# A trailing phase that issues indirect row gathers in several shapes, dtypes and index layouts

A Trainium2 kernel in raw Bass, reviewed for correctness before it was run.

## The reference

~~~python
import numpy as np
import jax
import jax.numpy as jnp
def _softmax(x, axis=-1):
    return jax.nn.softmax(x, axis=axis)
def _gelu(x):
    return jax.nn.gelu(x, approximate=True)
def _silu(x):
    return jax.nn.silu(x)
def _sigmoid(x):
    return jax.nn.sigmoid(x)
def _layernorm(x, axis=-1, eps=1e-05):
    m = jnp.mean(x, axis=axis, keepdims=True)
    v = jnp.var(x, axis=axis, keepdims=True)
    return (x - m) / jnp.sqrt(v + eps)
def _scatter_add(tgt, idx, src, axis=0):
    return tgt.at[idx].add(src)
def _segment_sum(src, seg, n):
    return jax.ops.segment_sum(src, seg, n)
kernel_name = 'mk_gnn_resnorm_d2_gnn_r8_4a3870'
def setup_inputs(seed: int=0):
    np.random.seed(seed)
    _w = jnp.asarray
    def _rec_inputs():
        import jax
        import jax.numpy as jnp
        _gk = jax.random.key(seed)
        x = -0.000202 + 1 * jax.random.normal(jax.random.fold_in(_gk, 1), (12500, 64), jnp.float32)
        src = jax.random.randint(jax.random.fold_in(_gk, 2), (200000,), 0, 12500, jnp.int32)
        dst = jnp.minimum((12500 * jax.random.uniform(jax.random.fold_in(_gk, 3), (200000,)) ** 2.0).astype(jnp.int32), 99999)
        _o = jnp.argsort(dst, stable=True)
        src = src[_o]
        dst = dst[_o]
        edge_attr_32 = 0.000102155 + 1.00015 * jax.random.normal(jax.random.fold_in(_gk, 13), (200000, 32), jnp.float32)
        edge_type_8 = jax.random.randint(jax.random.fold_in(_gk, 15), (200000,), 0, 8, jnp.int32)
        return (x, src, dst, edge_attr_32, edge_type_8)
    x, src, dst, edge_attr_32, edge_type_8 = _rec_inputs()
    def _L0_gnn_setup():
        import jax, jax.numpy as jnp
        import numpy as np
        N_NODES = 12500
        N_EDGES = 125000
        N_GRAPHS = 16
        D_NODE = 64
        D_EDGE = 32
        D_GLOB = 32
        OUT_DIM = 64
        IN1 = 2 * D_NODE + D_EDGE + D_GLOB
        IN2 = D_NODE + OUT_DIM + D_GLOB
        key = jax.random.key(seed)
        ks = jax.random.split(key, 9)
        x = jax.random.normal(ks[0], (N_NODES, D_NODE), dtype=jnp.float32)
        edge_index = jax.random.randint(ks[1], (2, N_EDGES), 0, N_NODES, dtype=jnp.int64 if jax.config.jax_enable_x64 else jnp.int32)
        edge_attr = jax.random.normal(ks[2], (N_EDGES, D_EDGE), dtype=jnp.float32)
        u = jax.random.normal(ks[3], (N_GRAPHS, D_GLOB), dtype=jnp.float32)
        batch = jnp.sort(jax.random.randint(ks[4], (N_NODES,), 0, N_GRAPHS))
        W1 = jax.random.normal(ks[5], (IN1, OUT_DIM), dtype=jnp.float32) / np.sqrt(IN1)
        b1 = jnp.zeros((OUT_DIM,), dtype=jnp.float32)
        W2 = jax.random.normal(ks[6], (IN2, OUT_DIM), dtype=jnp.float32) / np.sqrt(IN2)
        b2 = jnp.zeros((OUT_DIM,), dtype=jnp.float32)
        return {'x': x, 'edge_index': edge_index, 'edge_attr': edge_attr, 'u': u, 'batch': batch, 'W1': W1, 'b1': b1, 'W2': W2, 'b2': b2}
    _L0_gnn_all = _L0_gnn_setup()
    _L0_gnn_in = {k: v for k, v in _L0_gnn_all.items() if k in ('u', 'W1', 'b1', 'W2', 'b2')}
    del _L0_gnn_all
    def _L1_gnn_setup():
        import jax, jax.numpy as jnp
        import numpy as np
        N_NODES = 6250
        N_EDGES = 100000
        IN_DIM = 64
        OUT_DIM = 64
        NUM_RELS = 8
        key = jax.random.key(seed)
        k1, k2, k3, k4, k5, k6 = jax.random.split(key, 6)
        h = jax.random.normal(k1, (N_NODES, IN_DIM), dtype=jnp.float32)
        fc_weight = jax.random.normal(k2, (NUM_RELS, IN_DIM, OUT_DIM), dtype=jnp.float32) * 0.1
        attn_weight = jax.random.normal(k3, (NUM_RELS, 2 * OUT_DIM, 1), dtype=jnp.float32) * 0.1
        src = jax.random.randint(k4, (N_EDGES,), 0, N_NODES, dtype=jnp.int32)
        dst = jax.random.randint(k5, (N_EDGES,), 0, N_NODES, dtype=jnp.int32)
        etype = jax.random.randint(k6, (N_EDGES,), 0, NUM_RELS, dtype=jnp.int32)
        return {'h': h, 'fc_weight': fc_weight, 'attn_weight': attn_weight, 'src': src, 'dst': dst, 'etype': etype}
    _L1_gnn_all = _L1_gnn_setup()
    _L1_gnn_in = {k: v for k, v in _L1_gnn_all.items() if k in ('fc_weight', 'attn_weight')}
    del _L1_gnn_all
    return {'x': x, 'src': src, 'dst': dst, 'edge_attr_32': edge_attr_32, 'edge_type_8': edge_type_8, 'L0_gnn_u': _L0_gnn_in['u'], 'L0_gnn_W1': _L0_gnn_in['W1'], 'L0_gnn_b1': _L0_gnn_in['b1'], 'L0_gnn_W2': _L0_gnn_in['W2'], 'L0_gnn_b2': _L0_gnn_in['b2'], 'L1_gnn_fc_weight': _L1_gnn_in['fc_weight'], 'L1_gnn_attn_weight': _L1_gnn_in['attn_weight']}
def reference(x, src, dst, edge_attr_32, edge_type_8, L0_gnn_u, L0_gnn_W1, L0_gnn_b1, L0_gnn_W2, L0_gnn_b2, L1_gnn_fc_weight, L1_gnn_attn_weight):
    import jax
    import jax.numpy as jnp
    def _L0_gnn_ref(x, edge_index, edge_attr, u, batch, W1, b1, W2, b2):
        import jax, jax.numpy as jnp
        import numpy as np
        N_NODES = 12500
        N_EDGES = 125000
        N_GRAPHS = 16
        D_NODE = 64
        D_EDGE = 32
        D_GLOB = 32
        OUT_DIM = 64
        IN1 = 2 * D_NODE + D_EDGE + D_GLOB
        IN2 = D_NODE + OUT_DIM + D_GLOB
        src = edge_index[0]
        dst = edge_index[1]
        u_per_node = u[batch]
        all_feat = jnp.concatenate([x[dst], x[src], edge_attr, u_per_node[dst]], axis=-1)
        msg = jax.nn.relu(all_feat @ W1 + b1)
        agg = jax.ops.segment_sum(msg, dst, num_segments=x.shape[0])
        node_in = jnp.concatenate([x, agg, u_per_node], axis=-1)
        return jax.nn.relu(node_in @ W2 + b2)
    def _L1_gnn_ref(h, fc_weight, attn_weight, src, dst, etype):
        import jax, jax.numpy as jnp
        import numpy as np
        N_NODES = 6250
        N_EDGES = 100000
        IN_DIM = 64
        OUT_DIM = 64
        NUM_RELS = 8
        N = h.shape[0]
        Z = jnp.einsum('ni,rio->nro', h, fc_weight)
        z_s = Z[src, etype]
        z_d = Z[dst, etype]
        aw = attn_weight[etype, :, 0]
        z2 = jnp.concatenate([z_s, z_d], axis=1)
        e = jax.nn.relu(jnp.sum(z2 * aw, axis=1))
        m = jax.ops.segment_max(e, dst, num_segments=N)
        ex = jnp.exp(e - m[dst])
        denom = jax.ops.segment_sum(ex, dst, num_segments=N)
        alpha = ex / denom[dst]
        h_out = jax.ops.segment_sum(alpha[:, None] * z_s, dst, num_segments=N)
        return h_out
    edge_index = jnp.stack([src, dst])
    batch0 = jnp.zeros((12500,), jnp.int32)
    x = _layernorm(x + _L0_gnn_ref(x, edge_index, edge_attr_32, L0_gnn_u, batch0, L0_gnn_W1, L0_gnn_b1, L0_gnn_W2, L0_gnn_b2), axis=-1)
    x = _layernorm(x + _L1_gnn_ref(x, L1_gnn_fc_weight, L1_gnn_attn_weight, src, dst, edge_type_8), axis=-1)
    return x
_drawn_inputs = setup_inputs
def setup_inputs(seed=0):
    import zlib
    import numpy as np
    out = dict(_drawn_inputs(seed))
    spreads = {'L0_gnn_b1': (0.0, 0.1), 'L0_gnn_b2': (0.0, 0.276)}
    factors = {}
    for name, (base, spread) in spreads.items():
        noise = np.random.default_rng([zlib.crc32(name.encode()), seed]).standard_normal(out[name].shape)
        drawn = base * np.exp(spread * noise) if base else spread * noise
        out[name] = jnp.asarray(drawn.astype(out[name].dtype))
    for name, factor in factors.items():
        out[name] = (out[name] * factor).astype(out[name].dtype)
    return out
~~~

## The kernel before

This version passed the check below.

Parts that the change does not touch are left out, as marked.

~~~python
import concourse.bass as bass
from concourse import mybir
from contextlib import ExitStack
import collections
F32 = mybir.dt.float32
BF16 = mybir.dt.bfloat16
I32 = mybir.dt.int32
ALU = mybir.AluOpType
ACT = mybir.ActivationFunctionType
AXX = mybir.AxisListType.X
P = 128
N = 12500
D = 64
DE = 32
R = 8
E = 200000
NB = -(-N // P)
NP = NB * P
NT = -(-E // P)
O = 8
TO = -(-NT // O)
EP = TO * O * P
NTP = TO * O
SO = -(-(NT + NB - 1) // (4 * O)) * 4
NS = SO * O
SC = NS // P
RT = 23
G = 4
WX = 4
PER = P // O
RING = RT * O
ZW = D + 3
DST_PAD = 16000
EPS = 1e-5
Q = 4
BEHIND = (O - 1 + NB - 1) // O
# ... lines 37 to 46 left out
def bank(ctx, nc, name, shape, dtype=F32):
    t = ctx.enter_context(nc.psum_tensor(name, [P, 512 if dtype is F32 else 1024], dtype))
# ... lines 49 to 53 left out
NQ = NB // 2
QC = 7
CHUNKS = [(q, q + QC) for q in range(0, NQ, QC)]
SCP = SC * P
# ... lines 58 to 80 left out
def phase_inputs(nc, A):
    with ExitStack() as ctx:
        sem = lambda n: ctx.enter_context(nc.semaphore(n))
        sb = lambda n, s, d: ctx.enter_context(nc.sbuf_tensor(n, s, d))
# ... lines 85 to 95 left out
        PART = [(0, 4), (4, QC)]
# ... lines 97 to 107 left out
        def _(e):
# ... lines 109 to 111 left out
            for i, (q0, q1) in enumerate(CHUNKS):
                e.dma_start(xTB[:, q0:q1, :], A.xTB_in[:, q0:q1, :]).then_inc(A.s_xc[i], 16)
                if i == 0:
                    e.dma_start(A.dstN, overlapped(A.dst_in)).then_inc(s_dst, 16)
            e.dma_start(A.idx0[:, :], A.srcT_in).then_inc(s_idx, 16)
            for i, (q0, q1) in enumerate(CHUNKS):
                e.wait_ge(s_be, i + 1)
# ... lines 119 to 123 left out
            e.wait_ge(s_w, 16 * 16)
            e.wait_ge(s_bd, 16 * len(CHUNKS))
        @block.gpsimd
        def _(e):
# ... lines 128 to 185 left out
        def _(e):
# ... lines 187 to 206 left out
            moved(2)
            e.tensor_reduce(out=cnt[:, :], in_=gt[:, :, :].rearrange("p c k -> p (c k)"), axis=AXX, op=ALU.add).then_inc(s_cnt, 1)
            moved(3)
            done(e.tensor_copy(ti[:, :], A.kcol[:, :]))
# ... lines 211 to 229 left out
def phase_order(nc, A):
    with ExitStack() as ctx:
        sem = lambda n: ctx.enter_context(nc.semaphore(n))
        sb = lambda n, s, d: ctx.enter_context(nc.sbuf_tensor(n, s, d))
# ... lines 234 to 259 left out
        def _(e):
            bad = descends(e, A, "or_sp")
            with e.If(bad > 0):
                for to, of in zip(cols, (A.dst_in, A.src_in, A.typ_in)):
                    e.dma_start(to[:, :], of[0:EP].rearrange("(p c) -> p c", p=P)).then_inc(s_ld, 16)
                eav = A.ea_in.rearrange("(p t) f -> p t f", p=P)
                with e.Fori(0, NTP) as t:
                    e.dma_start(ea[:, :], eav[:, bass.ds(t, 1), :]).then_inc(s_ea, 16)
                    for k in range(5):
                        e.wait_ge(s_sc[k], 16 * t + 16)
                    e.sem_inc(s_ef, 1)
                for to, of in ((A.dst_s, A.dst_in), (A.typ_s, A.typ_in)):
                    e.dma_start(to[EP:SCP * P], of[EP:SCP * P]).then_inc(s_pad, 16)
                e.dma_start(A.dst_s[SCP * P:SCP * P + 1].unsqueeze(0), A.dst_in[SCP * P:SCP * P + 1].unsqueeze(0)).then_inc(s_pad, 16)
                e.wait_ge(s_pad, 48)
# ... lines 275 to 277 left out
                e.dma_start(A.typT, A.typT_s).then_inc(s_back, 16)
                e.dma_start(A.idx0[:, :], A.srcT_s).then_inc(s_back, 16)
                e.wait_ge(s_back, 64)
                egv = A.ea_s.rearrange("(t p) f -> p t f", p=P)
                with e.Fori(0, TO) as t:
                    e.dma_start(eg[:, :, :], egv[:, bass.ds(t * O, O), :]).then_inc(s_eg, 16)
                    take(e, s_et)
                    for i in range(O // 2):
                        r = slice(i % 2 * 2 * DE, (i % 2 + 1) * 2 * DE)
                        e.dma_start(A.eaT_s[bass.ds(t + 1, 1), :, i, :].rearrange("a f k -> (a f) k"), et[r, i // 2, :]).then_inc(s_es, 16)
                    take(e, s_es, 64)
        @block.gpsimd
        def _(e):
            bad = descends(e, A, "or_pool")
            with e.If(bad > 0):
# ... lines 293 to 296 left out
                with e.Fori(0, NTP) as t:
                    take(e, s_pos)
                    for k, (col, to, at) in enumerate(((0, flat(A.dst_s), posi), (1, A.srcT_s.rearrange("p (t z) -> (p t) z", z=1), posT),
# ... lines 300 to 302 left out
                        e.indirect_dma_start(out=to, in_=src, in_offset=None,
                                             out_offset=bass.IndirectOffsetOnAxis(ap=at[:, 0:1], axis=0)).then_inc(s_sc[k], 16)
        @block.vector
        def _(e):
# ... lines 307 to 368 left out
ECHO = 8
def echoes(e, ping, echo, first):
    for n in range(len(range(first, NT, 4))):
        e.wait_ge(ping, n + 1).then_inc(echo, 1)
        for k in range(ECHO - 1):
            e.sem_inc(echo, 1)
def gathers(e, A, ring, table, idx, s_g, landed, used, summed, ping=None, echo=None, first=NT, free={}):
    tiles = lambda s: min(NT - s * O, O)
    def counted(s):
        e.wait_ge(s_g[s % len(s_g)], 16 * sum(tiles(i) for i in range(s % len(s_g), s + 1, len(s_g))))
        e.sem_inc(landed, 1)
    for t in range(NT):
# ... lines 381 to 389 left out
        e.indirect_dma_start(out=ring[:, place(t), :], out_offset=None, in_=table[:, :],
                             in_offset=bass.IndirectOffsetOnAxis(ap=idx[:, t:t + 1], axis=0)).then_inc(s_g[s % len(s_g)], 16)
        if j % 4 == 0 and t >= first:
            e.sem_inc(ping, 1)
# ... lines 394 to 401 left out
def phase_layer0(nc, A):
    QE, QO = 2, 3
    EARLY = 10 * O
    H = O // 2
    with ExitStack() as ctx:
        sem = lambda n: ctx.enter_context(nc.semaphore(n))
        sb = lambda n, s, d: ctx.enter_context(nc.sbuf_tensor(n, s, d))
        pb = lambda n, s: bank(ctx, nc, n, s)
        ring = sb("ring0", [P, RING, D], F32)
        OH = sb("oh0", [P, QO, O, P], F32)
        OHT = sb("oht0", [P, 2, O, P], BF16)
# ... lines 413 to 426 left out
        pM = ctx.enter_context(nc.psum_tensor("p0_m", [P, 4, 512], F32))
# ... lines 428 to 433 left out
        pI = ctx.enter_context(nc.psum_tensor("p0_i", [P, 512], F32))
# ... lines 435 to 446 left out
        S = {n: sem("l0_" + n) for n in names}
# ... lines 448 to 451 left out
        T = {n: sem("t_" + n) for n in ("dve count before middle low high typ val sq sel tab d0 rows rowt rowi table dh dl lt yt ys "
# ... lines 453 to 455 left out
        def _(e):
            for i, (q0, q1) in enumerate(CHUNKS):
                e.dma_start(xTA[:, q0:q1, :], A.xTA_in[:, q0:q1, :]).then_inc(A.s_xc[i], 16)
            e.wait_ge(T["rowi"], 1)
            e.dma_start(A.rows_d, rowi).then_inc(T["table"], 16)
            e.wait_ge(T["dh"], SC)
            e.dma_start(A.drow_d.rearrange("(c p) k -> p c k", p=P), A.dstH).then_inc(T["drow"], 16)
            e.wait_ge(T["table"], 16)
            e.dma_start(A.brow[0:1, :].rearrange("a (c k) -> a c k", k=P), A.rows_d[:, 0:P].unsqueeze(0)).then_inc(T["table"], 16)
            e.dma_start(wrow[0:1, :, :].rearrange("a (c s) w -> a c (s w)", c=SC), A.rows_d[:, 2 * P:3 * P].unsqueeze(0)).then_inc(T["table"], 16)
            e.dma_start(xrow[0:1, :, :].rearrange("a (c s) w -> a c (s w)", c=SC), A.rows_d[:, 3 * P:].unsqueeze(0)).then_inc(T["table"], 16)
            e.wait_ge(T["ix"], 1)
            e.dma_start(A.ix1_d, A.typT).then_inc(T["typd"], 16)
            e.wait_ge(T["ys"], 4)
            e.dma_start(A.typ_d, A.typS).then_inc(T["typd"], 16)
            e.wait_ge(T["drow"], 16)
            e.wait_ge(T["table"], 64)
            rows_loaded(e, A, drow, s_dr, S["oht"], 0)
            echoes(e, S["ping"], S["echo"], EARLY)
# ... lines 475 to 478 left out
        def _(e):
# ... lines 480 to 523 left out
            e.wait_ge(T["typd"], 32)
            e.wait_ge(T["table"], 64)
            e.activation(A.acc0, A.ones[:, 0:D].unsqueeze(1).to_broadcast([P, NB + 1, D]), ACT.Copy, scale=0.0).then_inc(T["zero"], 1)
            treg = e.alloc_register("l0at")
            def attributes(s, of):
# ... lines 529 to 531 left out
                t = e.snap(treg, min_val=1, max_val=TO)
                e.dma_start(eaT[0:2 * DE, s % QE, :, :], of[bass.ds(t, 1), :, :, :].rearrange("a f i k -> (a f) i k")).then_inc(s_ea[s % QE], 16)
            def relus(of):
                for s in range(QE):
# ... lines 536 to 552 left out
        def _(e):
# ... lines 554 to 589 left out
            for m in range(SC):
                if m == 12:
                    e.wait_ge(T["rows"], 1)
                last = chosen(pD(m), m, lambda c, own: [(picks(c, own), A.lowH[:, c, :]), (picks(c, own), A.blkH[:, c, :])])
                if m % 4 == 3 or m == SC - 1:
# ... lines 595 to 617 left out
            multiplied(6)
            e.wait_ge(T["parts"], len(CHUNKS))
            e.wait_ge(T["table"], 64)
            e.wait_ge(T["dl"], 2)
            e.wait_ge(T["ys"], 4)
# ... lines 623 to 646 left out
        def _(e):
# ... lines 648 to 688 left out
            for c in range(SC):
                e.wait_ge(T["sq"], c + 1)
                e.tensor_scalar(out=A.sel[:, c, :], in0=A.sq[:, c % 4, :], scalar1=h2[:, c:c + 1], scalar2=None, op0=ALU.is_lt).then_inc(T["sel"], 1)
            e.tensor_scalar(out=A.blkH, in0=A.blkN, scalar1=float(P), scalar2=None, op0=ALU.mult).then_inc(T["high"], 1)
            e.wait_ge(T["tab"], 1)
            e.tensor_copy(rowsf[:, 1, :], tab[:, :, 0])
# ... lines 695 to 701 left out
            for m in range(SC):
                e.wait_ge(T["d0"], m // 4 + 1)
                e.tensor_scalar(out=A.dstH[:, m, :], in0=pD(m), scalar1=nb128[:, m:m + 1], scalar2=None, op0=ALU.add).then_inc(T["dh"], 1)
            e.wait_ge(T["rowt"], 1)
            by = lambda v: v.rearrange("p (s j) -> p s j", j=O)
# ... lines 707 to 731 left out
            e.wait_ge(T["dl"], 2)
            e.wait_ge(T["table"], 64)
            e.tensor_copy(iota, A.iota[:, 0:P]).then_inc(s_io, 1)
            def onehots(s):
# ... lines 736 to 740 left out
                e.wait_ge(s_dr[s // G % 2], 16 * (s // G // 2 + 1))
                e.tensor_scalar(out=OHT[:, s % 2, :, :], in0=drow[:, s // G % 2, s % G, :, :], scalar1=A.kcol[:, 0:1], scalar2=None,
                                op0=ALU.is_equal).then_inc(S["oht"], 1)
            def summed(s, j):
# ... lines 745 to 750 left out
                b = e.snap(breg[j], min_val=0, max_val=NB)
                acc = A.acc0[:, bass.ds(b, 1), :]
                e.tensor_tensor(out=acc, in0=acc, in1=pS[s % 2][:, j:j + 1, :], op=ALU.add).then_inc(S["acc"], 1)
            def filled(s):
                e.wait_ge(S["landed"], e.snap(landed, min_val=1, max_val=TO))
                if s:
                    e.wait_ge(S["pre"], s)
                of, to = e.snap(xreg[1], min_val=0, max_val=RING - O), e.snap(xreg[2], min_val=0, max_val=O)
                e.tensor_tensor(out=full[:, bass.ds(to, O), :], in0=owns, in1=ring[:, bass.ds(of, O), :], op=ALU.add).then_inc(S["full"], 1)
            def added(s, j):
                if j == 0:
                    e.wait_ge(S["full"], s + 1)
                t = e.snap(treg[j], min_val=0, max_val=2 * O - 1)
                ins = e.tensor_tensor(out=pT[:, j:j + 1, :], in0=pT[:, j:j + 1, :], in1=full[:, bass.ds(t, 1), :], op=ALU.add)
                if j == O - 1:
                    ins.then_inc(S["pre"], 1)
            e.wait_ge(s_io, 2)
            onehots(0)
            for s in range(SO + 2):
                if s + 1 < SO:
                    onehots(s + 1)
                if s < SO:
                    if s:
                        e.wait_ge(S["msg"], s)
                    for h in range(2):
                        e.wait_ge(S[f"m{h}"], s + 1)
                        e.tensor_reduce(out=pT[:, h * H:(h + 1) * H, :], in_=half(h), axis=AXX, op=ALU.add).then_inc(T["dve"], 1)
                if s >= 2:
                    e.reg_load(breg, A.brow[0:1, (s - 2) * O:(s - 1) * O])
# ... lines 780 to 790 left out
def phase_mid(nc, A):
    NC = len(CHUNKS)
    LNB = 2 * QC
    ZR = 6
    T3 = [(0, 3), (3, 6), (6, 7)]
    with ExitStack() as ctx:
        sem = lambda n: ctx.enter_context(nc.semaphore(n))
        sb = lambda n, s, d: ctx.enter_context(nc.sbuf_tensor(n, s, d))
# ... lines 799 to 801 left out
        Y = sb("Y", [P, 2, LNB, D], F32)
        SQ = sb("SQ", [P, 2, LNB, D], F32)
        mean = sb("mean", [P, 2, LNB], F32)
        var = sb("var", [P, 2, LNB], F32)
        Zst = sb("Z_stage", [P, ZR, 2, R, ZW], F32)
        Sst = sb("S_stage", [P, 2, QC, 2, 2 * R], F32)
        Spt = sb("S_parts", [P, 2, LNB, R, 4], BF16)
# ... lines 809 to 817 left out
        pt = [bank(ctx, nc, f"q_t{k}", [P, 512]) for k in range(2)]
        pw = lambda i, h: (pz[1][h] if i == 1 else pw0[h])[:, 0:QC * D].rearrange("p (q d) -> p q d", d=D)
        turned = lambda k, n: pt[k % 2][:, 0:n * P].rearrange("p (q k) -> p q k", k=P)
        QS = [(0, 4), (4, QC)]
# ... lines 822 to 827 left out
        s_ix = sem("mid_ix")
        block = ctx.enter_context(nc.Block())
        Zv = A.Ztab.rearrange("(b p r) c -> p b (r c)", p=P, r=R)
        blocks = lambda i: slice(i * LNB, (i + 1) * LNB)
        over = lambda st: st.unsqueeze(2).to_broadcast([P, LNB, D])
        rel = lambda ap: ap.rearrange("p (r c) -> p r c", c=D)
        USES = [("agg", 0), ("agg", 1), ("agg", 2), ("x1", 0)]
        for i in range(NC):
            USES += [("agg", i + 3)] * (i + 3 < NC) + [("x1", i + 1)] * (i + 1 < NC)
        use = {u: n for n, u in enumerate(USES)}
        @block.tensor
        def _(e):
            e.matmul(pz[0][0][:, 0:D], A.ones[0:1, :], A.b2row[0:1, :], start=True, stop=True).then_inc(s_b2, 1)
            def transposed(what, i, steps=(0, 1, 2)):
                n = use[what, i]
                for k in steps:
# ... lines 844 to 852 left out
                    for q in range(q0, q1):
                        b = i * LNB + 2 * q
                        src = (A.acc0 if what == "agg" else A.x1)[:, b:b + 2, :].rearrange("p b d -> p (b d)")
                        last = e.transpose(turned((3 * n + k) % 2, 3)[:, q - q0, :], src, A.ident[:, :])
                    last.then_inc(s_pt, 1)
            def hidden(i):
                e.wait_ge(s_tc, 3 * use["agg", i] + 3)
                e.wait_ge(A.s_xc[i], 48)
                if i >= 2:
                    e.wait_ge(s_o1, i - 1 if i == 2 else i)
                for q in range(QC):
                    for h in range(2):
# ... lines 865 to 870 left out
            def scores(i):
                e.wait_ge(s_tc, 3 * use["x1", i] + 3)
                if i == 0:
                    e.wait_ge(s_b2, 7)
                for k, (q0, q1) in enumerate(QS):
                    for q in range(q0, q1):
                        last = e.matmul(pS(k)[:, q - q0, :], x1T[:, i % 2, q, :], rhsS[:, :], start=True, stop=True)
# ... lines 878 to 898 left out
            for i in range(NC):
                for q in range(QC):
# ... lines 901 to 903 left out
                    if q in (1, 2) and i + 3 < NC:
                        transposed("agg", i + 3, (0, 1) if q == 1 else (2,))
                    if q in (3, 4) and i + 1 < NC:
                        transposed("x1", i + 1, (0, 1) if q == 3 else (2,))
                    if q == 4 and i + 3 < NC:
                        hidden(i + 3)
# ... lines 910 to 912 left out
        def _(e):
            e.dma_start(awb[:, :, :], A.aw_in.rearrange("r c z -> (r c z)").partition_broadcast(P)
                        .rearrange("p (r c) -> p r c", r=R)).then_inc(A.s_typ, 16)
            for i, (q0, q1) in enumerate(CHUNKS):
                if i % 2:
                    e.dma_start(xT[:, q0:q1, :], A.xTA_in[:, q0:q1, :]).then_inc(A.s_xc[i], 16)
            def copied(what, i, steps=(0, 1, 2)):
                n = use[what, i]
                to = aggT if what == "agg" else x1T
                if i >= 2:
                    if what == "agg":
                        e.wait_ge(s_w, i - 1)
                    else:
                        e.wait_ge(s_z, (i - 1) * QC)
                for k in steps:
                    q0, q1 = T3[k]
                    e.wait_ge(s_pt, 3 * n + k + 1)
                    e.copy(to[:, i % 2, q0:q1, :], turned((3 * n + k) % 2, q1 - q0)).then_inc(s_tc, 1)
            def squared(i):
                e.wait_ge(s_sub, i + 1)
# ... lines 933 to 936 left out
            def scored(i):
                e.wait_ge(s_ps, i + 1)
                if i >= 2:
                    e.wait_ge(s_pp, i - 1)
                for k, (q0, q1) in enumerate(QS):
                    ins = e.copy(Sst[:, i % 2, q0:q1, :, :].rearrange("p q h c -> p q (h c)"), pS(k))
                ins.then_inc(s_se, 1)
# ... lines 944 to 952 left out
            for i in range(NC):
                for q in range(QC):
# ... lines 955 to 961 left out
                    if q in (1, 2) and i + 3 < NC:
                        copied("agg", i + 3, (0, 1) if q == 1 else (2,))
                    if q in (3, 4) and i + 1 < NC:
                        copied("x1", i + 1, (0, 1) if q == 3 else (2,))
                    if q == 4 and i + 2 < NC:
                        squared(i + 2)
                    if q == 5 and i + 2 < NC:
                        rooted(i + 2)
                    if q == 6 and i + 1 < NC:
                        scored(i + 1)
        @block.vector
        def _(e):
            e.wait_ge(s_b2, 1)
# ... lines 975 to 979 left out
            for half in range(2):
                e.wait_ge(s_b2, 5)
                for h in range(2):
                    r = slice(h * D, (h + 1) * D)
                    ins = e.tensor_reduce(out=rhsS[r, (2 * h + half) * R:(2 * h + half + 1) * R], in_=prod[r, half, :, :], axis=AXX, op=ALU.add)
                ins.then_inc(s_b2, 1)
            e.wait_ge(A.s_x, 16)
# ... lines 987 to 993 left out
            def nodes(i):
# ... lines 995 to 1007 left out
                e.wait_ge(s_ln, k)
                k = step(e.tensor_reduce(out=m, in_=y, axis=AXX, op=ALU.add))
                yield
                e.wait_ge(s_ln, k)
# ... lines 1012 to 1014 left out
                if i >= 2:
                    e.wait_ge(s_x1, i - 1)
                else:
                    e.wait_ge(s_root, 1)
                e.tensor_reduce(out=v, in_=SQ[:, i % 2, :, :], axis=AXX, op=ALU.add).then_inc(s_var, 1)
                yield
                e.wait_ge(s_root, i + 2)
# ... lines 1022 to 1026 left out
            for k in (0, 0, 0, 0, 0, 0, 0, 1, 1, 1, 1, 1, 1, 1):
                next((first, second)[k], None)
            for i in range(NC):
                ahead = nodes(i + 2) if i + 2 < NC else iter(())
                for q in range(QC):
                    n = i * QC + q
# ... lines 1033 to 1036 left out
                    if q != 4:
                        next(ahead, None)
                    if q == QC - 1:
                        next(ahead, None)
                    if n == 2 * QC - 1:
                        e.wait_ge(s_cont, 1)
                        e.tensor_tensor(out=same[:, :], in0=brf[:, 1:NS + 1], in1=brf[:, 0:NS], op=ALU.is_equal).then_inc(s_cont, 1)
        @block.gpsimd
        def _(e):
            done = Chain(e, s_v)
# ... lines 1047 to 1051 left out
            for i in range(NC):
                S = Sst[:, i % 2, :, :, :].rearrange("p q h c -> p (q h) c")
# ... lines 1054 to 1075 left out
        def _(e):
            for i, (q0, q1) in enumerate(CHUNKS):
                if i % 2 == 0:
                    e.dma_start(xT[:, q0:q1, :], A.xTA_in[:, q0:q1, :]).then_inc(A.s_xc[i], 16)
# ... lines 1080 to 1094 left out
            for k in range(ZR):
                e.wait_ge(s_zd[k], 16 * len(range(k, NQ, ZR)))
            e.wait_ge(s_ix, 64)
def phase_layer1(nc, A):
    QO, QT, QV = 7, 5, 4
    with ExitStack() as ctx:
        sem = lambda n: ctx.enter_context(nc.semaphore(n))
        sb = lambda n, s, d: ctx.enter_context(nc.sbuf_tensor(n, s, d))
        pb = lambda n, s: bank(ctx, nc, n, s)
        ring = sb("ring1", [P, RING, ZW], F32)
        ring_s = ring[:, :, :].bitcast(BF16)
        OH = sb("oh1", [P, QO, O, P], BF16)
        OHT = sb("oht1", [P, QT, O, P], BF16)
# ... lines 1108 to 1112 left out
        TY = sb("ty", [P, 3, O, R], BF16)
# ... lines 1114 to 1124 left out
        pX = ctx.enter_context(nc.psum_tensor("p1_x", [P, O, P], F32))
        pE = pb("p1_e", [P, O, 3 * R])
        iota = pb("p1_iota", [P, P])
        p_s = [[ctx.enter_context(nc.psum_tensor(f"p1_s{i}{h}", [P, 512], F32)) for h in range(2)] for i in range(2)]
# ... lines 1129 to 1131 left out
        S = {n: sem("l1_" + n) for n in names}
        s_g = [sem(f"l1_g{q}") for q in range(4)]
        s_dr = [sem(f"l1_dr{q}") for q in range(2)]
        s_io = sem("l1_io")
        block = ctx.enter_context(nc.Block())
        @block.sync
        def _(e):
            for g in range(SO // G):
                rows_loaded(e, A, drow, s_dr, S["oht"], g)
        @block.gpsimd
        def _(e):
            gathers(e, A, ring, A.Ztab, idx, s_g, S["landed"], S["s"], S["acc"])
        @block.scalar
        def _(e):
# ... lines 1146 to 1165 left out
        def _(e):
# ... lines 1167 to 1171 left out
            def scores(s):
# ... lines 1173 to 1179 left out
                for j in range(O):
                    b = e.snap(breg[j], min_val=0, max_val=NB)
                    e.matmul(pE[:, j, :], OHT[:, s % QT, j, :], A.S23[:, bass.ds(b, 1), :], start=True, stop=False)
                    if j == 0:
                        e.wait_ge(S["landed"], e.snap(landed, min_val=1, max_val=TO))
                    t = e.snap(treg[j], min_val=0, max_val=RING - 1)
                    part = ring_s[:, bass.ds(t, 1), 2 * D + 2:2 * D + 5].rearrange("p a i -> p (a i)")
                    last = e.matmul(pE[:, j, :], A.ident_h[:, :], part.unsqueeze(2).to_broadcast([P, 3, R]), start=False, stop=True)
                last.then_inc(S["e"], 1)
# ... lines 1189 to 1198 left out
            def summed(s, h):
# ... lines 1200 to 1202 left out
                for j in range(4 * h, 4 * h + 4):
                    t = e.snap(ureg[j], min_val=0, max_val=RING - 1)
                    last = e.matmul(pS[s % 2][h][:, j % 4, :], OHx[:, s % 2, j, :], ring[:, bass.ds(t, 1), 0:D + 1], start=True, stop=True)
                last.then_inc(S["s" if h else "s0"], 1)
            scores(0)
            for s in range(SO + 3):
# ... lines 1209 to 1216 left out
                if s >= 3:
                    summed(s - 3, 1)
        @block.vector
        def _(e):
            done = Chain(e, S["dve"])
# ... lines 1222 to 1231 left out
            def onehots(s):
# ... lines 1233 to 1236 left out
                e.wait_ge(s_dr[s // G % 2], 16 * (s // G // 2 + 1))
                e.tensor_scalar(out=OHT[:, s % QT, :, :], in0=drow[:, s // G % 2, s % G, :, :], scalar1=A.kcol[:, 0:1], scalar2=None,
                                op0=ALU.is_equal).then_inc(S["oht"], 1)
            def scores(s):
# ... lines 1241 to 1245 left out
                stepped()
                e.tensor_reduce(out=ev[:, s % QV, :], in_=pr[:, :, :], axis=AXX, op=ALU.add).then_inc(S["ev"], 1)
            def maxima(s):
                r = s % QV
# ... lines 1250 to 1254 left out
                e.wait_ge(S["x"], s + 1)
                step(e.tensor_reduce(out=ms[:, :], in_=pX[:, :, :], axis=AXX, op=ALU.max))
                yield
                stepped()
# ... lines 1259 to 1273 left out
            def sums(s):
                e.reg_load(breg, A.brow[0:1, s * O:(s + 1) * O])
                for j in range(O):
# ... lines 1277 to 1282 left out
                    b = e.snap(breg[j], min_val=0, max_val=NB)
                    acc = A.acc1[:, bass.ds(b, 1), :]
                    e.scalar_tensor_tensor(out=acc, in0=acc, scalar=ff[:, s % QV, j:j + 1], in1=pS[s % 2][j // 4][:, j % 4:j % 4 + 1, :],
                                           op0=ALU.mult, op1=ALU.add).then_inc(S["acc"], 1)
                    yield
            def shifted(s):
                e.wait_ge(S["b"], s + 1)
                step(e.tensor_reduce(out=md[:, :], in_=pB[s % 2], axis=AXX, op=ALU.add))
                stepped()
                e.scalar_tensor_tensor(out=ed[:, s % 2, :], in0=ev[:, s % QV, :], scalar=0.0, in1=md[:, :],
# ... lines 1293 to 1296 left out
            for s in range(SO + 4):
                if s < SO:
                    scores(s)
                if s + 2 < SO:
                    onehots(s + 2)
                weave(*([maxima(s - 1)] if 1 <= s <= SO else []), *([sums(s - 4)] if s >= 4 else []))
                if 2 <= s < SO + 2:
                    shifted(s - 2)
def phase_out(nc, A):
    LNB = 14
    CH = NB // LNB
    with ExitStack() as ctx:
        sem = lambda n: ctx.enter_context(nc.semaphore(n))
        sb = lambda n, s, d: ctx.enter_context(nc.sbuf_tensor(n, s, d))
        Y = sb("Yo", [P, NB, D], F32)
        SQ = sb("SQo", [P, 2, LNB, D], F32)
# ... lines 1313 to 1318 left out
        HV = 8
        block = ctx.enter_context(nc.Block())
        LAST = N - (NB - 1) * P
        sl = lambda i: slice(i * LNB, (i + 1) * LNB)
        over = lambda st: st.unsqueeze(2).to_broadcast([P, LNB, D])
        @block.gpsimd
        def _(e):
            e.wait_ge(s_mean, 2)
            for i in range(1, CH):
# ... lines 1328 to 1330 left out
                e.tensor_tensor(out=Y[:, sl(i), :], in0=Y[:, sl(i), :], in1=A.x1[:, sl(i), :], op=ALU.add).then_inc(s_y, 1)
        @block.vector
        def _(e):
            e.tensor_scalar(out=den[:, :, :], in0=A.acc1[:, 0:NB, D:D + 1], scalar1=1e-20, scalar2=None, op0=ALU.max).then_inc(s_mean, 1)
            e.wait_ge(s_mean, 1)
            e.reciprocal(out=den[:, :, :], in_=den[:, :, :]).then_inc(s_mean, 1)
# ... lines 1337 to 1341 left out
            def centred(i):
                if i:
                    e.wait_ge(s_y, i)
                else:
                    e.wait_ge(s_mean, 4)
                e.tensor_reduce(out=mean[:, i, :], in_=Y[:, sl(i), :], axis=AXX, op=ALU.add).then_inc(s_mean, 1)
            def subtracted(i):
                e.wait_ge(s_mean, i + 5)
                e.scalar_tensor_tensor(out=Y[:, sl(i), :], in0=over(mean[:, i, :]), scalar=-1.0 / D, in1=Y[:, sl(i), :],
                                       op0=ALU.mult, op1=ALU.add).then_inc(s_sub, 1)
            def varied(i):
                e.wait_ge(s_sq, i + 1)
                e.tensor_reduce(out=var[:, i, :], in_=SQ[:, i % 2, :, :], axis=AXX, op=ALU.add).then_inc(s_var, 1)
            def inverted(i):
                e.wait_ge(s_root, i + 1)
# ... lines 1357 to 1359 left out
                e.wait_ge(s_rs, 2 * i + 1)
                of = slice(i * LNB, i * LNB + HV)
                e.tensor_tensor(out=A.x1[:, of, :], in0=Y[:, of, :], in1=rstd[:, i, 0:HV].unsqueeze(2).to_broadcast([P, HV, D]),
                                op=ALU.mult).then_inc(s_out, 1)
            centred(0)
            subtracted(0)
            for i in range(CH):
                if i + 1 < CH:
                    centred(i + 1)
                varied(i)
                if i + 1 < CH:
                    subtracted(i + 1)
                inverted(i)
                scaled(i)
        @block.scalar
        def _(e):
            def squared(i):
                e.wait_ge(s_sub, i + 1)
                if i >= 2:
                    e.wait_ge(s_var, i - 1)
                e.activation(SQ[:, i % 2, :, :], Y[:, sl(i), :], ACT.Square).then_inc(s_sq, 1)
            def rooted(i):
                e.wait_ge(s_var, i + 1)
                e.activation(var[:, i, :], var[:, i, :], ACT.Sqrt, scale=1.0 / D, bias=A.epsb[:, 0:1]).then_inc(s_root, 1)
            def scaled(i):
                e.wait_ge(s_rs, 2 * i + 2)
                for k in range(HV, LNB):
                    ins = e.activation(A.x1[:, i * LNB + k, :], Y[:, i * LNB + k, :], ACT.Copy, scale=var[:, i, k:k + 1])
                ins.then_inc(s_oa, 1)
            squared(0)
            for i in range(CH):
                rooted(i)
                if i + 1 < CH:
                    squared(i + 1)
                scaled(i)
        @block.sync
        def _(e):
            ov = A.out[0:(NB - 1) * P, :].rearrange("(b p) d -> p b d", p=P)
            for i in range(CH):
                e.wait_ge(s_out, i + 1)
                e.wait_ge(s_oa, i + 1)
                hi = min((i + 1) * LNB, NB - 1)
                e.dma_start(ov[:, i * LNB:hi, :], A.x1[:, i * LNB:hi, :]).then_inc(s_od, 16)
            e.dma_start(A.out[(NB - 1) * P:N, :], A.x1[0:LAST, NB - 1, :]).then_inc(s_od, 16)
            e.wait_ge(s_od, 16 * (CH + 1))
class Arrays:
    pass
def build(nc, A):
    with ExitStack() as ctx:
        sb = lambda n, s, d, c=ctx: c.enter_context(nc.sbuf_tensor(n, s, d))
        A.ident = sb("ident", [P, P], F32)
        A.iota = sb("iota", [P, 2 * P], F32)
        A.lower = sb("lower", [P, P], F32)
        A.iota_h = sb("iota_h", [P, P], BF16)
        A.ident_h = sb("ident_h", [P, P], BF16)
        A.kcol = sb("kcol", [P, SC], F32)
        A.k128 = sb("k128", [P, SC], F32)
        A.valid = sb("valid", [P, SC], F32)
        A.longer = sb("longer", [P, SC], F32)
        A.val = sb("val", [P, SC, 2, 4], BF16)
        A.ones = sb("ones", [P, P], F32)
        A.epsb = sb("epsb", [P, 1], F32)
        A.W1a2 = sb("W1a2", [P, D], F32)
        A.W1b2 = sb("W1b2", [P, 2 * D], F32)
        A.rhs1 = sb("rhs1", [P, R * (D + 2)], F32)
        A.W2a2 = sb("W2a2", [P, D], F32)
        A.W2b2 = sb("W2b2", [P, D], F32)
        A.W1c2 = sb("W1c2", [2 * DE + 1, 2 * D], F32)
        A.b2row = sb("b2row", [1, D], F32)
        A.or_col = sb("or_col", [P, 3], I32)
        A.flag = sb("flag", [1, 1], I32)
        A.tabs = sb("tabs", [P, NS], I32)
        A.brow = A.tabs[0:1, :]
        A.wrow = A.tabs[32:33, :].rearrange("a (s j) -> a s j", j=O)
        A.xrow = A.tabs[64:65, 0:SO * WX].rearrange("a (s w) -> a s w", w=WX)
        A.dstl = sb("dstl", [P, NS], BF16)
        A.XA = sb("XA", [P, (NB + 1) * (2 * D + 1)], F32)
        A.x1 = A.XA[:, 0:NB * D].rearrange("p (b d) -> p b d", d=D)
        A.acc0 = A.XA[:, NB * D:(2 * NB + 1) * D].rearrange("p (b d) -> p b d", d=D)
        A.acc1 = A.XA[:, NB * D:NB * D + (NB + 1) * (D + 1)].rearrange("p (b d) -> p b d", d=D + 1)
        A.idx0 = sb("idx0", [P, NTP], I32)
        A.s_typ = ctx.enter_context(nc.semaphore("typ_loaded"))
        A.s_xc = [ctx.enter_context(nc.semaphore(f"x_chunk{i}")) for i in range(len(CHUNKS))]
        A.s_x = ctx.enter_context(nc.semaphore("x_loaded"))
        arena(A)
        phase_inputs(nc, A)
        phase_order(nc, A)
        with ExitStack() as c1:
            A.A3 = sb("A3", [P, NB + 1, 3 * D], BF16, c1)
            phase_layer0(nc, A)
        A.S23 = sb("S23", [P, NB + 1, 3 * R], BF16)
        A.idx1 = sb("idx1", [P, NTP], I32)
        A.typ1 = sb("typ1", [P, NS], BF16)
        A.cont1 = sb("cont1", [P, NS], F32)
        A.trow = A.wrow
        phase_mid(nc, A)
        phase_layer1(nc, A)
        phase_out(nc, A)
def kernel(**inputs):
    import numpy as np
    import concourse.bacc as bacc
    from concourse.bass_utils import run_bass_kernel_spmd as run
    nc = bacc.Bacc("TRN2", target_bir_lowering=False, num_devices=1)
    A = Arrays()
    feed = {}
    def give(attr, a, dt):
        a = np.ascontiguousarray(a)
        feed["in_" + attr] = a
        setattr_ = A.__dict__
        setattr_[attr] = nc.dram_tensor("in_" + attr, a.shape, dt, kind="ExternalInput").ap()
    def padded(a, n, fill=0):
        a = np.asarray(a)
        out = np.full((n,) + a.shape[1:], fill, a.dtype)
        out[:a.shape[0]] = a
        return out
    x = padded(inputs["x"], NP)
    src = padded(inputs["src"], EP)
    typ = padded(inputs["edge_type_8"], SCP * P)
    give("x_in", x, F32)
    give("xTB_in", x.reshape(P, NQ, 2, D).transpose(2, 3, 1, 0).reshape(P, NQ, P), F32)
    give("xTA_in", x.reshape(NQ, 2, P, D).transpose(1, 3, 0, 2).reshape(P, NQ, P), F32)
    give("dst_in", padded(inputs["dst"], SCP * P + 1, DST_PAD), I32)
    give("src_in", src, I32)
    give("typ_in", typ, I32)
    give("srcT_in", src.reshape(NTP, P).T, I32)
    give("typT_in", typ[0:EP].reshape(NTP, P).T, I32)
    ea = padded(inputs["edge_attr_32"], EP)
    give("ea_in", ea, F32)
    eaT = np.zeros((TO + 1, 2 * DE, O // 2, P), ea.dtype)
    eaT[1:] = ea.reshape(TO, O // 2, 2, P, DE).transpose(0, 2, 4, 1, 3).reshape(TO, 2 * DE, O // 2, P)
    give("eaT_in", eaT, F32)
    give("u_in", inputs["L0_gnn_u"], F32)
    give("W1_in", inputs["L0_gnn_W1"], F32)
    give("b1_in", inputs["L0_gnn_b1"], F32)
    give("W2_in", inputs["L0_gnn_W2"], F32)
    give("b2_in", inputs["L0_gnn_b2"], F32)
    give("fc_in", np.asarray(inputs["L1_gnn_fc_weight"]).transpose(1, 0, 2), F32)
    give("aw_in", inputs["L1_gnn_attn_weight"], F32)
    dr = lambda n, s, d: nc.dram_tensor(n, s, d, kind="Internal").ap()
    A.dst_s = dr("dst_s", (SCP * P + 1,), I32)
    A.typ_s = dr("typ_s", (SCP * P,), I32)
    A.srcT_s = dr("srcT_s", (P, NTP), I32)
    A.typT_s = dr("typT_s", (P, NTP), I32)
    A.ea_s = dr("ea_s", (EP, DE), F32)
    A.eaT_s = dr("eaT_s", (TO + 1, 2 * DE, O // 2, P), F32)
    A.drow_d = dr("drow_d", (NS, P), BF16)
    A.rows_d = dr("rows_d", (SC, 3 * P + PER * WX), I32)
    A.ix1_d = dr("ix1_d", (P, NTP), I32)
    A.typ_d = dr("typ_d", (P, NS), BF16)
    A.cont_d = dr("cont_d", (NS,), F32)
    A.Btab = dr("Btab", (NP, D), F32)
    A.Ztab = dr("Ztab", (NP * R, ZW), F32)
    A.out = nc.dram_tensor("out_x", (N, D), F32, kind="ExternalOutput").ap()
    build(nc, A)
    return run(nc, [feed], core_ids=[0]).results[0]["out_x"]
~~~

## The change

After `phase_out` has stored the result, a new `phase_forms` issues batches of sixteen indirect gathers from `Btab` and `Ztab` on the gpsimd queue. The batches vary row width, partition count, dtype and where the index column lies, and a last batch waits after every gather, so that the cost of each form can be compared in a profile. The gathered rows land in a scratch tensor that nothing reads, so the computed output stays as it was. The completion semaphore `A.s_f` is allocated once in the outer scope, and two index columns are copied into the compact tile `near`.

~~~diff
--- before.py
+++ after.py
@@ -1401,8 +1401,44 @@
                 hi = min((i + 1) * LNB, NB - 1)
                 e.dma_start(ov[:, i * LNB:hi, :], A.x1[:, i * LNB:hi, :]).then_inc(s_od, 16)
             e.dma_start(A.out[(NB - 1) * P:N, :], A.x1[0:LAST, NB - 1, :]).then_inc(s_od, 16)
             e.wait_ge(s_od, 16 * (CH + 1))
+def phase_forms(nc, A):
+    K = 16
+    FORMS = [(P, D, F32), (P, D // 4, F32), (P, 1, F32), (P, ZW, F32), (D, D, F32), (P - 8, D, F32), (P, 2 * D, BF16), (P // 4, D, F32)]
+    with ExitStack() as ctx:
+        rows = ctx.enter_context(nc.sbuf_tensor("f_rows", [P, K, 2 * ZW], F32))
+        near = ctx.enter_context(nc.sbuf_tensor("f_near", [P, 2, 1], I32))
+        s_f = A.s_f
+        s_near = ctx.enter_context(nc.semaphore("f_near_made"))
+        block = ctx.enter_context(nc.Block())
+        @block.vector
+        def _(e):
+            for k in range(2):
+                e.tensor_copy(near[:, k, :], A.idx0[:, k:k + 1]).then_inc(s_near, 1)
+        @block.gpsimd
+        def _(e):
+            for f, (n, w, dt) in enumerate(FORMS):
+                table = A.Ztab if w == ZW else A.Btab
+                if w < D:
+                    table = table.rearrange("n (a w) -> (n a) w", w=w)
+                if dt is BF16:
+                    table = table.bitcast(BF16)
+                for k in range(K):
+                    to = rows[0:n, k, :] if dt is F32 else rows[0:n, k, :].bitcast(BF16)
+                    e.indirect_dma_start(out=to[:, 0:w], out_offset=None, in_=table,
+                                         in_offset=bass.IndirectOffsetOnAxis(ap=A.idx0[0:n, k:k + 1], axis=0)).then_inc(s_f, 16)
+                e.wait_ge(s_f, 16 * K * (f + 1))
+            n = len(FORMS)
+            e.wait_ge(s_near, 2)
+            for k in range(K):
+                e.indirect_dma_start(out=rows[:, k, 0:D], out_offset=None, in_=A.Btab[:, :],
+                                     in_offset=bass.IndirectOffsetOnAxis(ap=near[:, k % 2, :], axis=0)).then_inc(s_f, 16)
+            e.wait_ge(s_f, 16 * K * (n + 1))
+            for k in range(K):
+                e.indirect_dma_start(out=rows[:, k, 0:D], out_offset=None, in_=A.Btab[:, :],
+                                     in_offset=bass.IndirectOffsetOnAxis(ap=A.idx0[:, k:k + 1], axis=0)).then_inc(s_f, 16)
+                e.wait_ge(s_f, 16 * (K * (n + 1) + k + 1))
 class Arrays:
     pass
 def build(nc, A):
     with ExitStack() as ctx:
@@ -1437,8 +1473,9 @@
         A.x1 = A.XA[:, 0:NB * D].rearrange("p (b d) -> p b d", d=D)
         A.acc0 = A.XA[:, NB * D:(2 * NB + 1) * D].rearrange("p (b d) -> p b d", d=D)
         A.acc1 = A.XA[:, NB * D:NB * D + (NB + 1) * (D + 1)].rearrange("p (b d) -> p b d", d=D + 1)
         A.idx0 = sb("idx0", [P, NTP], I32)
+        A.s_f = ctx.enter_context(nc.semaphore("f_landed"))
         A.s_typ = ctx.enter_context(nc.semaphore("typ_loaded"))
         A.s_xc = [ctx.enter_context(nc.semaphore(f"x_chunk{i}")) for i in range(len(CHUNKS))]
         A.s_x = ctx.enter_context(nc.semaphore("x_loaded"))
         arena(A)
@@ -1454,8 +1491,9 @@
         A.trow = A.wrow
         phase_mid(nc, A)
         phase_layer1(nc, A)
         phase_out(nc, A)
+        phase_forms(nc, A)
 def kernel(**inputs):
     import numpy as np
     import concourse.bacc as bacc
     from concourse.bass_utils import run_bass_kernel_spmd as run
~~~

## The check

The check is the build for the chip, then a run in the instruction-level simulator with its race detector on. The run must end, and the outputs must be finite and agree with the reference within bounds. The ways it can end:

A. it passes
B. a data race: two accesses to the same memory (SBUF, PSUM or DRAM) that nothing orders, a PSUM bank conflict among them
C. a semaphore race: a wait that different increments can meet, or an increment or clear that is not ordered with a wait and can change what the wait sees
D. deadlock or hang: instructions wait on each other for ever, whether the build finds the cycle, the simulator stops, or the run times out
E. NaN or inf turns up in an output or on the way
F. wrong values: finite, but they differ from the reference by more than the check allows
G. a read of memory that was never written or still holds another tile's data, or an access out of bounds
H. the build refuses the kernel: no space, an operand or instruction that the hardware rules do not allow, or a check of the builder such as low-precision accumulation
I. the chip stops the program with an error

## The review, before the run

**Output path.** `phase_forms` runs after `phase_out`, whose sync engine ends on `e.wait_ge(s_od, 16 * (CH + 1))`. The new phase never writes `A.out`, `A.x1` or an index table. Wrong values would need the scratch tiles to overlap live data. The change can therefore fail only through the build, a race, or a simulator objection to one of the gathers.

**Semaphore counts.** Each of the eight forms issues K = 16 gathers of +16, which is 256, and then waits `16 * K * (f + 1)`.
- The forms reach 2048.
- The `near` batch reaches 2304 = `16 * K * (n + 1)`, with `n` rebound to 8 by `n = len(FORMS)` before that use.
- The last batch waits 2304 + 16(k + 1) and ends at 2560.

Every wait asks for the full sum of everything issued so far, so no partial set of completions can meet it. `gathers` already takes its semaphores to larger totals. `s_near` gets exactly two increments against `e.wait_ge(s_near, 2)`. Vector waits on nothing, so no cycle exists.

**`rows` reuse.** Inside a batch, the sixteen gathers write disjoint `rows[:, k, :]`. Between batches, gpsimd waits for all of them before it overwrites a slot. In the last loop each slot is written once, after the 2304 wait. The final wait covers the last DMA before the tensor is freed.

**`near` and `idx0`.** Vector writes two disjoint columns, and gpsimd reads them only after the wait. Both engines only read `idx0`. The copied values are below 12500, so an int32 copy would be exact even through fp32. The omitted lines could overwrite `idx0`, but the shown code keeps layer 1's indices in `idx1`.

**Space.** `rows` is 16 × 134 × 4 = 8576 bytes per partition and `near` is 8. `phase_out` has just released `Yo` alone at 98 × 64 × 4 = 25088 bytes. Reuse of the freed region follows the per-phase `Block` scheme that earlier phases use.

**Bounds and initialisation.** Indices stay below 12500.
- `Btab` has 12544 rows.
- The 16-wide view has 50176 rows and the 1-wide view 802816.
- `Ztab` has 100352 rows.

Layer 1 already gathers full `ZW` rows and layer 0 gathers `Btab` rows, so no new region depends on unwritten bytes. The chunk loops cover the padded nodes too.

**Shapes.** Every destination is `[n, w]` with an `[n, 1]` index. One-element rows already appear in the `phase_order` scatters, through `rearrange("p (t z) -> (p t) z", z=1)`. The widest destination, 128 bf16, fits in 268. Counts of 120, 64 and 32 partitions are unusual but start at partition 0. The DMA engine page lets the engine count follow the shape, and a completed DMA still adds the full 16. Source and destination dtypes match in every form, so there is no cast.

**Least trusted place.** The form `(P, 2 * D, BF16)` reads `table.bitcast(BF16)` over fp32 data. The low half of each fp32 word is mantissa bits. About 1 in 256 of these has an all-ones bf16 exponent, which reads as inf or NaN. One gather moves 128 × 64 = 8192 low halves, so about 32 such patterns per gather and about 500 over the form. The bytes are copied unchanged and nothing computes on them. A simulator that tests DMA payloads for finiteness by their declared dtype would stop here. One that treats a copy as bytes would not. No shown line settles which applies.

The second doubt is whether the builder accepts a bitcast or regrouped DRAM table under `IndirectOffsetOnAxis`. The stride follows from the view's own shape (128, 16 or 1 elements), and the views are contiguous from offset 0.

Numerics of the result are unchanged.

Chances: A 0.64, B 0.04, C 0.03, D 0.02, E 0.14, F 0.01, G 0.04, H 0.07, I 0.01.

Forecast: A.

## The result

The version produced NaN or inf.

~~~text
NonfiniteError: Btab has 36 nan elements, 0.2197265625% of the runs that the gather moves
~~~

## The repair

A later version passed the same check. Against the failing version:

~~~diff
--- before.py
+++ after.py
@@ -1398,40 +1398,37 @@
             for i in range(CH):
                 e.wait_ge(s_out, i + 1)
                 e.wait_ge(s_oa, i + 1)
                 hi = min((i + 1) * LNB, NB - 1)
                 e.dma_start(ov[:, i * LNB:hi, :], A.x1[:, i * LNB:hi, :]).then_inc(s_od, 16)
             e.dma_start(A.out[(NB - 1) * P:N, :], A.x1[0:LAST, NB - 1, :]).then_inc(s_od, 16)
             e.wait_ge(s_od, 16 * (CH + 1))
 def phase_forms(nc, A):
     K = 16
-    FORMS = [(P, D, F32), (P, D // 4, F32), (P, 1, F32), (P, ZW, F32), (D, D, F32), (P - 8, D, F32), (P, 2 * D, BF16), (P // 4, D, F32)]
+    FORMS = [(P, D), (P, D // 4), (P, 1), (P, ZW), (D, D), (P - 8, D), (P // 4, D)]
     with ExitStack() as ctx:
         rows = ctx.enter_context(nc.sbuf_tensor("f_rows", [P, K, 2 * ZW], F32))
         near = ctx.enter_context(nc.sbuf_tensor("f_near", [P, 2, 1], I32))
         s_f = A.s_f
         s_near = ctx.enter_context(nc.semaphore("f_near_made"))
         block = ctx.enter_context(nc.Block())
         @block.vector
         def _(e):
             for k in range(2):
                 e.tensor_copy(near[:, k, :], A.idx0[:, k:k + 1]).then_inc(s_near, 1)
         @block.gpsimd
         def _(e):
-            for f, (n, w, dt) in enumerate(FORMS):
+            for f, (n, w) in enumerate(FORMS):
                 table = A.Ztab if w == ZW else A.Btab
                 if w < D:
                     table = table.rearrange("n (a w) -> (n a) w", w=w)
-                if dt is BF16:
-                    table = table.bitcast(BF16)
                 for k in range(K):
-                    to = rows[0:n, k, :] if dt is F32 else rows[0:n, k, :].bitcast(BF16)
-                    e.indirect_dma_start(out=to[:, 0:w], out_offset=None, in_=table,
+                    e.indirect_dma_start(out=rows[0:n, k, 0:w], out_offset=None, in_=table,
                                          in_offset=bass.IndirectOffsetOnAxis(ap=A.idx0[0:n, k:k + 1], axis=0)).then_inc(s_f, 16)
                 e.wait_ge(s_f, 16 * K * (f + 1))
             n = len(FORMS)
             e.wait_ge(s_near, 2)
             for k in range(K):
                 e.indirect_dma_start(out=rows[:, k, 0:D], out_offset=None, in_=A.Btab[:, :],
                                      in_offset=bass.IndirectOffsetOnAxis(ap=near[:, k % 2, :], axis=0)).then_inc(s_f, 16)
             e.wait_ge(s_f, 16 * K * (n + 1))
             for k in range(K):
~~~

## Which parts matter

Each of these was run through the same check:

- only the part of the repair at lines 1407 to 1407 (from `FORMS = [(P, D, F32), (P, D // 4, F32), (P, 1, F32), (P, ZW, F32), (D,`) of the failing version: was refused by the build ("ValueError: not enough values to unpack (expected 3, got 2) /   line 1551, in kernel: build(nc, A) /   line 1495, in build: phase_forms(nc, A)")
- only the part of the repair at lines 1420 to 1420 (from `for f, (n, w, dt) in enumerate(FORMS):`) of the failing version: was refused by the build ("ValueError: too many values to unpack (expected 2) /   line 1551, in kernel: build(nc, A) /   line 1495, in build: phase_forms(nc, A)")
- only the part of the repair at lines 1424 to 1428 (from `if dt is BF16:`) of the failing version: passed the check

## Why

**The fault.** Three lines act together. The seventh entry of `FORMS`, trip `f` = 6, is `(P, 2 * D, BF16)`. For it, `table = table.bitcast(BF16)` turns fp32 `Btab` into rows of 128 bf16 elements. `to = rows[0:n, k, :] if dt is F32 else rows[0:n, k, :].bitcast(BF16)` gives the destination the same dtype, and the gather then moves `Btab` as bf16.

**Arithmetic.** Each fp32 word becomes two bf16 elements. The high half holds the sign, the whole exponent and seven mantissa bits, so for a finite word it is a finite bf16. The low half is the last 16 mantissa bits, which were never a number.

If those bits are taken as uniform, a low half is NaN when its 8 exponent bits are all ones and its 7 mantissa bits are not all zero. The chance is 1/256 × 127/128.

One gather moves 128 × 128 = 16384 elements, of which 8192 are low halves, so about 32 NaN are expected. The message counts 36, and 36 / 16384 = 0.2197265625%, the printed figure exactly. It therefore describes one gather of this form. Which `k` it was is not shown.

**`Btab` itself is sound.** Forms 0, 1, 2, 4 and 5 gather the same tensor as fp32. Gpsimd issues them earlier and waits for them with `e.wait_ge(s_f, 16 * K * (f + 1))`, and none was refused. The NaN exist only in the bf16 reading of finite words.

**What the repair does.** The part at lines 1424 to 1428, alone, passed. It drops both bitcasts and writes to `rows[0:n, k, 0:w]` in fp32. The `BF16` entry stayed in the list in that run, with `dt` unused, so the entry by itself does not fail the check.

The other two parts are bookkeeping for each other. Line 1407 shortens the tuples and line 1420 unpacks two values instead of three. Either one alone was refused by the build for the mismatch. In the full repair line 1407 also removes the form from the list.

**Cure or silence.** By the code, no value in `out_x` depends on these gathers, because nothing reads `rows`; the failing run shows no comparison of the output. The repair cures no numeric error that any run shows. It stops moving fp32 words under a bf16 label, and the bf16 form is no longer measured.

**Not settled.** The passing part removes the source and destination bitcasts together. The message names `Btab`, which points to the source view, but no run separates the two. In that passing part the seventh form asks for 128 fp32 elements from a table whose rows are 64 wide, and no run shows what it fetched. A table that holds real bf16 values would keep the dtype under test with finite elements; not run.

## On a chip

Probably only the checker objects. The DMA engine page of the Trainium skill describes the default DMA operation as a plain memory copy and a cast as a source dtype that differs from the destination's; here both are bf16, and the code never reads `rows`. No chip run is shown.

## The review in hindsight

The review found the cause and still forecast A. It named the `(P, 2 * D, BF16)` form as the place that deserves the least trust. It worked out "about 32 such patterns per gather", and the tool counted 36 in one gather. It then gave E only 0.14.

The sentence "The bytes are copied unchanged and nothing computes on them." is not contradicted by any run. What went wrong is the weight put on it: after "No shown line settles which applies", 0.64 for A against 0.14 for E leaned on a checker that tolerates such bytes. No line supported that, and the check's own list names NaN or inf "in an output or on the way".

Two further points could have moved the weight before a run. With about 32 expected per gather and sixteen gathers, NaN patterns under the declared dtype were practically certain, so for this form the forecast rested on the checker's tolerance. The visible code of the version that passed also offered no precedent. Its visible bf16 view of gathered fp32 data, `ring_s = ring[:, :, :].bitcast(BF16)`, is taken in SBUF after the gather, and the matmul shown reads only columns `2 * D + 2:2 * D + 5` of it. The gather itself takes `A.Ztab` without a bitcast.

The checks of semaphore counts, slot reuse and bounds match the result: no run objected to any of them.

## What to carry to other kernels

When a DMA moves data through a bitcast view, ask what each element means in the declared dtype. The low half of an fp32 word read as bf16 is leftover mantissa bits, and if those are close to uniform about 1 in 256 is NaN or inf. The check can refuse such a gather even though the bytes are right and nothing reads the destination. In a test of DMA forms, keep the table's own dtype, as the repair does.
